# A change to a kernel

A Trainium2 kernel in raw Bass. Each change is traced through the code before it is run; then its result is given, and at the end why.

## The inputs

From the reference program:

~~~python
kernel_name = 'mk_xattn_ffn_d1_seqx_r8_3313d6'
~~~

The reference program's inputs, by name, type and shape:

~~~text
x: float32 [4, 256, 128]
ctx_1024: float32 [4, 256, 128]
L0_ffn_Wq: float32 [128, 128]
L0_ffn_bq: float32 [128]
L0_ffn_Wk: float32 [128, 128]
L0_ffn_bk: float32 [128]
L0_ffn_Wv: float32 [128, 128]
L0_ffn_bv: float32 [128]
L0_ffn_Wo: float32 [128, 128]
L0_ffn_bo: float32 [128]
L0_ffn_router_w: float32 [128, 1]
L0_ffn_router_b: float32 [1]
L0_ffn_W1: float32 [4, 128, 512]
L0_ffn_b1: float32 [4, 512]
L0_ffn_W2: float32 [4, 512, 128]
L0_ffn_b2: float32 [4, 128]
L0_ffn_ln1_g: float32 [128]
L0_ffn_ln1_b: float32 [128]
L0_ffn_ln2_g: float32 [128]
L0_ffn_ln2_b: float32 [128]
~~~

## The kernel

This version passes the check below. Parts that the changes do not touch are left out, as marked.

~~~python
from contextlib import ExitStack
import numpy as np
import concourse.bass as bass
from concourse import mybir
ALU = mybir.AluOpType
ACT = mybir.ActivationFunctionType
AX = mybir.AxisListType
F32 = mybir.dt.float32
F32R = mybir.dt.float32r
BF16 = mybir.dt.bfloat16
I32 = mybir.dt.int32
P = 128
B, S = 4, 256
TT = S // P
D = 128
H = 16
HD = D // H
G = 4
HG = H // G
TERMS = 3
HR = TERMS * HD
GR = HG * HR
VC = 32
NE = 4
FF = 512
FC = FF // P
# ... lines 27 to 120 stand in the diff
    with ExitStack() as ctx:
        def sb(name, shape, dt=F32):
            return ctx.enter_context(nc.sbuf_tensor(name, shape, dt))
        def bank(name):
            return ctx.enter_context(nc.psum_tensor(name, [P, 512], F32))
        def sem(name):
            return ctx.enter_context(nc.semaphore(name))
        xb = [sb(f"xb{b}", [P, TT, D]) for b in range(B)]
        cb = [sb(f"cb{b}", [P, TT, D]) for b in range(B)]
        wqkv = sb("wqkv", [P, 3 * D])
        bqkv = sb("bqkv", [P, 3 * D])
        wo = sb("wo", [P, D])
        bo_b = sb("bo_b", [P, D])
        rw_b = sb("rw_b", [P, D])
        rb_b = sb("rb_b", [P, 1])
        g1_b = sb("g1_b", [P, D])
        be1_b = sb("be1_b", [P, D])
        g2_b = sb("g2_b", [P, D])
        be2_b = sb("be2_b", [P, D])
        w1 = sb("w1", [P, NE, FF])
        w2 = sb("w2", [P, NE, FC, D])
        b1_rows = sb("b1_rows", [NE * FC, P])
        b1_cols = sb("b1_cols", [P, NE * FC])
        b2_3 = sb("b2_3", [TERMS, NE * D])
        ident = sb("ident", [P, P])
# ... lines 146 to 150 left out
        b2_part = sb("b2_part", [TERMS, 3, NE * D], BF16)
        b2_left = sb("b2_left", [TERMS, 2, NE * D])
        b2_sel = sb("b2_sel", [TERMS, 3])
        b2_pick = sb("b2_pick", [TERMS, 2, NE * D])
        b2_bf = sb("b2_bf", [TERMS, NE, D], BF16)
# ... lines 156 to 163 left out
        q_rows = [sb(f"q_rows{a}", [P, G, S], F32R) for a in range(3)]
        k_rows = [sb(f"k_rows{a}", [GR, G, S]) for a in range(3)]
        keys_bd = [sb(f"keys_blockdiag{a}", [P, G, HG, S], F32R) for a in range(3)]
        values = [sb(f"values{a}", [P, TT, H, VC]) for a in range(3)]
# ... lines 168 to 170 left out
        heads_t = sb("heads_t", [P, G, S])
        recip = sb("recip", [P, TT, H])
        att = sb("att", [P, TT, D])
        x1 = [sb(f"x1_{b}", [P, TT, D]) for b in range(B)]
        src = sb("src", [P, TT, D])
        src_bo = [sb(f"src_bo{b}", [P, TT, D]) for b in range(B)]
        src_t = sb("src_t", [P, S])
        qkv = sb("qkv", [P, TT, 3 * D])
        att_t = sb("att_t", [P, S])
        res = sb("res", [P, TT, D])
        res_g = sb("res_g", [P, TT, D])
        h = sb("h", [P, TT, D])
        h_t = [sb(f"h_t{k}", [P, S]) for k in range(2)]
# ... lines 184 to 190 left out
        chosen = sb("chosen", [P, 2, NE, TT])
# ... lines 192 to 200 left out
        x_in = [sem(f"x_in{b}") for b in range(B)]
        c_in = [sem(f"c_in{b}") for b in range(B)]
        w_in, wf_in = sem("w_in"), sem("wf_in")
# ... lines 204 to 209 left out
        st_full, st_done = sem("st_full"), sem("st_done")
        sm_full, sm_done = sem("sm_full"), sem("sm_done")
# ... lines 212 to 230 left out
        h_done = sem("h_done")
        gain_done = [sem(f"gain_done{k}") for k in range(4)]
        route = sem("route")
        acc_done = sem("acc_done")
# ... lines 235 to 240 left out
        W_ALL, WF_ALL = 16 * 14, 16 * 4
        CONST_V = 7 + 3
        ROUTE = TT + 5 + NE
# ... lines 244 to 249 left out
        def operands(n):
            a, b = SEQ[n]
# ... lines 252 to 255 left out
        def _(sp):
            for b in range(2):
                sp.dma_start(xb[b][:], xr[b]).then_inc(x_in[b], 16)
            for k, w in enumerate((Wq, Wk, Wv)):
                sp.dma_start(wqkv[:, k * D:(k + 1) * D], w).then_inc(w_in, 16)
            for k, v in enumerate((bq, bk, bv)):
                sp.dma_start(bqkv[:, k * D:(k + 1) * D], row(v)).then_inc(w_in, 16)
            sp.dma_start(wo[:], Wo).then_inc(w_in, 16)
            for t, v in ((bo_b, bo), (g1_b, g1), (be1_b, be1), (g2_b, g2), (be2_b, be2)):
                sp.dma_start(t[:], row(v)).then_inc(w_in, 16)
            sp.dma_start(rw_b[:], row(rw.rearrange("d a -> (d a)"))).then_inc(w_in, 16)
            sp.dma_start(rb_b[:], rb.rearrange("(a d) -> a d", a=1).to_broadcast([P, 1])).then_inc(w_in, 16)
            for b in range(2, B):
                sp.dma_start(cb[b][:], cr[b]).then_inc(c_in[b], 16)
                sp.dma_start(xb[b][:], xr[b]).then_inc(x_in[b], 16)
            sp.dma_start(b1_rows[:], b1.rearrange("e (c p) -> (e c) p", p=P)).then_inc(wf_in, 16)
            sp.dma_start(b2_3[:], b2.rearrange("e d -> (e d)").rearrange("(a n) -> a n", a=1)
                         .to_broadcast([TERMS, NE * D])).then_inc(wf_in, 16)
            sp.dma_start(w1[:], W1.rearrange("e d f -> d e f")).then_inc(wf_in, 16)
            sp.dma_start(w2[:], W2.rearrange("e (c p) d -> p e c d", p=P)).then_inc(wf_in, 16)
            for b in range(B):
                sp.wait_ge(out_done, (b + 1) * TT)
                sp.dma_start(outr[b], out_sb[:]).then_inc(stored, 16)
            sp.wait_ge(stored, 16 * B)
        @block.gpsimd
        def _(pool):
            pool.memset(ident[:], 0.0).then_inc(zeroed, 1)
# ... lines 283 to 285 left out
            pool.affine_select(out=ident[:], in_=ident[:], compare_op=ALU.not_equal, fill=1.0, base=0,
                               pattern=[[-1, P]], channel_multiplier=1).then_inc(consts, 1)
            def norm_scale(k, b):
                pool.wait_ge(ve[k], b + 1)
                pool.tensor_tensor(rstd[k][:], var_eps[k][:], half[:], ALU.pow).then_inc(rs[k], 1)
# ... lines 291 to 294 left out
            def keys_low(n):
                pool.wait_ge(k_hi_done, n + 1)
                low_part(k_tok[n % 3], operands(n)[0], 1, 0, k_tok_done)
            def queries_low(n):
                pool.wait_ge(q_hi_done, n + 1)
                low_part(q_tok[n % 3], operands(n)[1], 2, 0, q_tok_done)
            def blocks(n, gp):
                pool.wait_ge(st_done, ST_USE[("stacks", n, gp)] + 1)
                for hh in range(HG):
                    pool.tensor_scalar(keys_bd[n % 3][0:GR, 2 * gp:2 * gp + 2, hh, :],
                                       k_rows[n % 3][:, 2 * gp:2 * gp + 2, :],
                                       head_rows[0:GR, hh:hh + 1], 0.0, ALU.mult, ALU.add)\
                        .then_inc(kbd_done, 1)
            def window(job, kb):
                pool.wait_ge(st_done, ST_USE[("scores", job, 2 * kb + 1)] + 1)
                sign = 1 if kb == 0 else -1
                p = probs[:, job % 2, kb, :, P:2 * P] if kb == 0 else probs[:, job % 2, kb, :, 0:P]
                pool.affine_select(out=p, in_=p, compare_op=ALU.is_ge, fill=0.0, base=0,
                                   pattern=[[0, HG], [-sign, P]], channel_multiplier=sign).then_inc(tri_done, 1)
            def source_bias(b):
                pool.wait_ge(nm[1], (b + 1) * TT)
                pool.tensor_tensor(src_bo[b][:], src[:], wide(bo_b), ALU.add).then_inc(srcbo_done, 1)
                pool.tensor_tensor(x1_b2[b][:], x1[b][:], wide(be2_b), ALU.add).then_inc(x1b_done, 1)
            keys_low(0)
            norm_scale(0, 0)
# ... lines 320 to 322 left out
            for k, (lo, hi, n) in enumerate(edges):
# ... lines 324 to 329 left out
                pool.wait_ge(consts, k + 2)
            queries_low(0)
            norm_scale(0, 1)
            blocks(0, 0)
            pool.memset(mask_above[:], 0.0).then_inc(zeroed, 1)
            pool.memset(mask_below[:], 0.0).then_inc(zeroed, 1)
            pool.wait_ge(zeroed, 5)
            pool.affine_select(out=mask_above[:], in_=mask_above[:], compare_op=ALU.is_ge, fill=MASKED,
                               base=0, pattern=[[0, 2], [-1, P]], channel_multiplier=1).then_inc(consts, 1)
            pool.affine_select(out=mask_below[:], in_=mask_below[:], compare_op=ALU.is_ge, fill=MASKED,
                               base=0, pattern=[[0, 2], [1, P]], channel_multiplier=-1).then_inc(consts, 1)
            blocks(0, 1)
            keys_low(1)
            queries_low(1)
            pool.memset(b2_sel[:], 0.0).then_inc(zeroed, 1)
            pool.wait_ge(zeroed, 6)
# ... lines 346 to 375 stand in the diff
                dve.memset(values[k][:].rearrange("p t h c -> p (t h c)"), 0.0).then_inc(consts_v, 1)
            dve.wait_ge(consts_v, 3)
            for k in range(3):
                dve.memset(values[k][:, :, :, HD:HD + 1], 1.0).then_inc(consts_v, 1)
            def norm_stats(k, v, b):
                for t in range(TT):
                    dve.bn_stats(stats[k][:, t, :], v[:, t, :]).then_inc(bn[k], 1)
                dve.wait_ge(bn[k], (b + 1) * TT)
                for t in range(TT):
                    dve.bn_aggr(mean_var[k][:, t, :], stats[k][:, t, :]).then_inc(ag[k], 1)
                dve.wait_ge(ag[k], (b + 1) * TT)
                dve.tensor_scalar(var_eps[k][:], mean_var[k][:, :, 1], EPS, None, ALU.add).then_inc(ve[k], 1)
            def normalise(k, dst, v, b):
                dve.wait_ge(rs[k], b + 1)
                for t in range(TT):
                    dve.tensor_scalar(dst[:, t, :], v[:, t, :], mean_var[k][:, t, 0:1], rstd[k][:, t:t + 1],
                                      ALU.subtract, ALU.mult).then_inc(nm[k], 1)
            def gained(k, dst, v, gain):
                for t in range(TT):
                    dve.scalar_tensor_tensor(out=dst[:, t, :], in0=v[:, t, :], scalar=mean_var[k][:, t, 0:1],
                                             in1=gain[:], op0=ALU.subtract, op1=ALU.mult)\
                        .then_inc(gain_done[k], 1)
            def scaled(k, dst, v, shift, b, done):
                dve.wait_ge(gain_done[k], (b + 1) * TT)
                dve.wait_ge(rs[k], b + 1)
                for t in range(TT):
                    dve.scalar_tensor_tensor(out=dst[:, t, :], in0=v[:, t, :], scalar=rstd[k][:, t:t + 1],
                                             in1=shift[t], op0=ALU.mult, op1=ALU.add).then_inc(done, 1)
            def norm1_stats(b):
                dve.wait_ge(x_in[b], 16)
                norm_stats(0, xb[b], b)
            def norm1(b):
                if b >= 2:
                    dve.wait_ge(q_tok_done, SEQ.index((0, b - 2)) + 1)
                normalise(0, xn[b % 2], xb[b], b)
            norm1_stats(0)
            norm1(0)
            norm1_stats(1)
            dve.memset(mx_hi[:].rearrange("p a b c -> p (a b c)"), 0.0).then_inc(consts_v, 1)
            norm1(1)
            dve.wait_ge(consts, 3)
            for k in range(3):
                dve.tensor_copy(keys_bd[k][GR:P, :, :, :].rearrange("p g h s -> p g (h s)")
                                .rearrange("p g (h s) -> p g h s", s=S),
                                head_rows[GR:P, :].rearrange("p (u h o) -> p u h o", u=1, o=1)
                                .to_broadcast([P - GR, G, HG, S])).then_inc(consts_v, 1)
                if k == 0:
                    dve.tensor_copy(ident_b[:], ident[:]).then_inc(ident_b_done, 1)
                    dve.memset(ones_bf[:], 1.0).then_inc(ident_b_done, 1)
            def sm_wait(use):
                dve.wait_ge(sm_full, SM_USE[use] + 1)
                return SM[SM_USE[use] % SM_BANKS]
            def maximum(job, j):
                tile = sm_wait(("scores", job, j))
                dve.tensor_reduce(mx[:, job % 2, j // 2, 2 * (j % 2):2 * (j % 2) + 2],
                                  tile[:].rearrange("p (h k) -> p h k", k=S), AX.X, ALU.max)\
                    .then_inc(sm_done, 1)
            def minus_maxima(job):
                dve.wait_ge(sm_done, SM_USE[("scores", job, 3)] + 1)
                if job >= 2:
                    dve.wait_ge(st_full, ST_USE[("maxima", job - 2)] + 1)
                pairs = mx_hi[:, job % 2, :, GR:GR + 2 * HG].rearrange("p t (h s) -> p t h s", s=2)
                dve.tensor_scalar(pairs[:, :, :, 0].bitcast(F32R), mx[:, job % 2], -1.0, None, ALU.mult)\
                    .then_inc(mxh_done, 1)
                dve.wait_ge(mxh_done, job + 1)
                dve.scalar_tensor_tensor(out=pairs[:, :, :, 1].bitcast(F32R), in0=mx[:, job % 2], scalar=-1.0,
                                         in1=pairs[:, :, :, 0], op0=ALU.mult, op1=ALU.subtract)\
                    .then_inc(mxl_done, 1)
            def divide(n, t):
                tile = sm_wait(("back", n, t))[:].rearrange("p (h c) -> p h c", c=VC)
                dve.reciprocal(recip[:, t, :], tile[:, :, HD]).then_inc(recip_done, 1)
                dve.wait_ge(recip_done, n * TT + t + 1)
                dve.tensor_tensor(att[:, t, :].rearrange("p (h e) -> p h e", e=HD), tile[:, :, 0:HD],
                                  recip[:, t, :].rearrange("p (h o) -> p h o", o=1)
                                  .to_broadcast([P, H, HD]), ALU.mult).then_inc(sm_done, 1)
            def first_residual(b):
                dve.wait_ge(sm_done, SM_USE[("back", SEQ.index((0, b)), 1)] + 1)
                dve.tensor_tensor(x1[b][:], xb[b][:], att[:], ALU.add).then_inc(x1_done, 1)
                dve.wait_ge(x1_done, b + 1)
                norm_stats(1, x1[b], b)
            def source(b):
                if b:
                    dve.wait_ge(srcbo_done, b)
                normalise(1, src, x1[b], b)
            def add_bias(b, t):
                if b == 0:
                    dve.wait_ge(w_in, W_ALL)
                else:
                    n = SEQ.index((1, b - 1))
                    dve.wait_ge(v_done, n + 1)
                    dve.wait_ge(q_tok_done, n + 1)
                tile = sm_wait(("project", b, t))
                dve.tensor_tensor(qkv[:, t, :], tile[:, 0:3 * D], bqkv[:], ALU.add).then_inc(sm_done, 1)
            def second_residual(b, t):
                dve.wait_ge(srcbo_done, b + 1)
                tile = sm_wait(("out_project", b, t))
                dve.tensor_tensor(res[:, t, :], tile[:, 0:D], src_bo[b][:, t, :], ALU.add).then_inc(sm_done, 1)
            def router(b):
                dve.wait_ge(h_done, (b + 1) * TT)
# ... lines 475 to 488 left out
                dve.tensor_scalar(expert[:], key_fi[:], NE - 1, None, ALU.bitwise_and).then_inc(route, 1)
                dve.wait_ge(route, done + 7)
                for e in range(NE):
                    dve.tensor_scalar(chosen[:, b % 2, e, :], expert[:], float(e), None, ALU.is_equal)\
                        .then_inc(route, 1)
            def add_expert(b, e):
# ... lines 495 to 499 left out
                else:
                    dve.wait_ge(acc_done, b * 8 + 2 * e)
                base = h if e == 0 else acc
                for t in range(TT):
                    dve.scalar_tensor_tensor(out=acc[:, t, :], in0=Y[:, t * D:(t + 1) * D],
                                             scalar=chosen[:, b % 2, e, t:t + 1], in1=base[:, t, :],
                                             op0=ALU.mult, op1=ALU.add).then_inc(acc_done, 1)
            def setup_b2(part):
                if part == 0:
                    dve.wait_ge(wf_in, WF_ALL)
                    dve.wait_ge(consts, 6)
                else:
                    dve.wait_ge(b2_step, part)
                if part in (0, 2, 4):
                    left = b2_left[:, part // 2 - 1, :] if part else b2_3[:]
                    ins = dve.tensor_copy(b2_part[:, part // 2, :], left)
                elif part in (1, 3):
                    left = b2_left[:, 0, :] if part == 3 else b2_3[:]
                    ins = dve.tensor_tensor(b2_left[:, part // 2, :], left, b2_part[:, part // 2, :], ALU.subtract)
                elif part == 5:
                    ins = dve.tensor_scalar(b2_pick[:, 0, :], b2_part[:, 0, :], b2_sel[:, 0:1], None, ALU.mult)
                else:
                    to = b2_pick[:, 1, :] if part == 6 else b2_bf[:].rearrange("r e d -> r (e d)")
                    k = part - 5
                    ins = dve.scalar_tensor_tensor(out=to, in0=b2_part[:, k, :], scalar=b2_sel[:, k:k + 1],
                                                   in1=b2_pick[:, k - 1, :], op0=ALU.mult, op1=ALU.add)
                ins.then_inc(b2_step, 1)
            for s in range(LAST_STEP):
# ... lines 528 to 566 stand in the diff
                            norm_stats(3, acc, b)
                            gained(3, acc_g, acc, g2_b)
                            dve.wait_ge(x1b_done, b + 1)
                            if b:
                                dve.wait_ge(stored, b * 16)
                            scaled(3, out_sb, acc_g, [x1_b2[b][:, t, :] for t in range(TT)], b, out_done)
        @block.scalar
        def _(act):
            for b in range(2):
                act.dma_start(cb[b][:], cr[b]).then_inc(c_in[b], 16)
            def high_part(dst, v, slots, done):
                stack = dst[:].rearrange("p t (h s e) -> p t h s e", s=TERMS, e=HD)
                a, z = slots
                for t in range(TT):
                    ins = act.copy(stack[:, t, :, a:z + 1:z - a, :],
                                   by_head(v)[:, t].rearrange("p h (o e) -> p h o e", o=1)
                                   .to_broadcast([P, H, 2, HD]))
                ins.then_inc(done, 1)
            def keys_high(n):
                a, b = SEQ[n]
                if a == 0:
                    act.wait_ge(c_in[b], 16)
                else:
                    act.wait_ge(sm_done, SM_USE[("project", b, 1)] + 1)
                high_part(k_tok[n % 3], operands(n)[0], (0, 2), k_hi_done)
            def queries_high(n):
                a, b = SEQ[n]
                if a == 0:
                    act.wait_ge(nm[0], (b + 1) * TT)
                high_part(q_tok[n % 3], operands(n)[1], (0, 1), q_hi_done)
            def place_values(n):
                if n < 3:
                    act.wait_ge(consts_v, 3)
                else:
                    act.wait_ge(pv_done, G * (n - 2))
                act.copy(values[n % 3][:, :, :, 0:HD], by_head(operands(n)[2])).then_inc(v_done, 1)
            def st_wait(use):
                act.wait_ge(st_full, ST_USE[use] + 1)
                return ST[ST_USE[use] % ST_BANKS]
            def stacks(n, k):
                tile = st_wait(("stacks", n, k))
                dst = k_rows[n % 3][:, 2 * k:2 * k + 2, :] if k < 2 else \
                    q_rows[n % 3][0:GR, 2 * (k - 2):2 * (k - 2) + 2, :]
                act.copy(dst, tile[0:GR, :].rearrange("p (g s) -> p g s", s=S)).then_inc(st_done, 1)
            def small(dst, use, rows=slice(0, P), cols=S):
                act.copy(dst, st_wait(use)[rows, 0:cols]).then_inc(st_done, 1)
            def exps(job, j):
# ... lines 614 to 616 left out
                act.activation(probs[:, job % 2, j // 2, 2 * (j % 2):2 * (j % 2) + 2, :],
                               tile[:].rearrange("p (h q) -> p h q", q=S), ACT.Exp,
                               scale=SCALE2 if SEQ[job // G][0] else 1.0).then_inc(st_done, 1)
            def evacuate_heads(job):
                k = job % G // 2
# ... lines 622 to 624 left out
            def relu(b, u):
                if u >= 2:
                    act.wait_ge(down_done, b * 8 + (u - 1))
                tile = st_wait(("up", b, u))
                for c in range(2):
                    ins = act.activation(hid[:, u % 2, c, :], tile[:, c * S:(c + 1) * S], ACT.Relu,
                                         bias=b1_cols[:, 2 * u + c:2 * u + c + 1])
                ins.then_inc(st_done, 1)
            keys_high(0)
            queries_high(0)
            for s in range(-1, LAST_STEP):
                if s == 0:
                    place_values(0)
                    keys_high(1)
                    queries_high(1)
                    place_values(1)
# ... lines 641 to 671 stand in the diff
                n = ST_USE[use]
                if n >= ST_BANKS:
                    pe.wait_ge(st_done, n - ST_BANKS + 1)
                return ST[n % ST_BANKS]
            def sm_bank(use):
                n = SM_USE[use]
                if n >= SM_BANKS:
                    pe.wait_ge(sm_done, n - SM_BANKS + 1)
                return SM[n % SM_BANKS]
            def single(done, n):
                if n >= 1:
                    pe.wait_ge(done, n)
            def stacks(n, k):
                if k % 2 == 0:
                    pe.wait_ge(k_tok_done if k < 2 else q_tok_done, n + 1)
                tok = (k_tok if k < 2 else q_tok)[n % 3]
                tile = st_bank(("stacks", n, k))
                for g in range(2):
                    for t in range(TT):
                        c = (2 * (k % 2) + g) * GR
                        ins = pe.transpose(tile[0:GR, g * S + t * P:g * S + (t + 1) * P],
                                           tok[:, t, c:c + GR].bitcast(F32), ident[:])
                ins.then_inc(st_full, 1)
            def query_major(job, j):
                n, g = divmod(job, G)
                qt, pr = divmod(j, 2)
                if j == 0:
                    pe.wait_ge(st_done, ST_USE[("stacks", n, 2 + g // 2)] + 1)
# ... lines 700 to 704 left out
                if SEQ[n][0] == 0:
# ... lines 706 to 710 left out
            def turn_maxima(job):
                pe.wait_ge(mxl_done, job + 1)
                tile = st_bank(("maxima", job))
                for qt in range(TT):
                    ins = pe.transpose(tile[:, qt * P:(qt + 1) * P], mx_hi[:, job % 2, qt, :], ident[:])
                ins.then_inc(st_full, 1)
            def key_major(job, j):
                n, g = divmod(job, G)
                kb, pr = divmod(j, 2)
                if j == 0:
                    pe.wait_ge(st_done, ST_USE[("maxima", job)] + 1)
                tile = st_bank(("scores", job, j))
# ... lines 723 to 726 left out
                ins.then_inc(st_full, 1)
            def weigh(job, kb):
                n, g = divmod(job, G)
                if SEQ[n][0] == 0:
                    pe.wait_ge(tri_done, 2 * (FIRST_JOBS.index(job)) + kb + 1)
                pe.wait_ge(st_done, ST_USE[("scores", job, 2 * kb + 1)] + 1)
# ... lines 733 to 736 left out
                for hh in range(HG):
                    ins = pe.matmul(PO[VC * hh:VC * (hh + 1), (g % 2) * S:(g % 2 + 1) * S],
                                    values[n % 3][:, kb, HG * g + hh, :], probs[:, job % 2, kb, hh, :],
                                    start=(kb == 0), stop=(kb == TT - 1))
                if kb == TT - 1:
                    ins.then_inc(pv_done, 1)
            def back(n, t):
                pe.wait_ge(po_done, 2 * n + 2)
                tile = sm_bank(("back", n, t))
                for g in range(G):
                    ins = pe.transpose(tile[:, g * P:(g + 1) * P], heads_t[:, g, t * P:(t + 1) * P],
                                       ident[:])
                ins.then_inc(sm_full, 1)
            def turn_small(v, use):
                tile = st_bank(use)
                for t in range(TT):
                    ins = pe.transpose(tile[:, t * P:(t + 1) * P], v[:, t, :], ident[:])
                ins.then_inc(st_full, 1)
            def project(lhs, rhs, width, t, of, use):
                pe.wait_ge(st_done, ST_USE[of] + 1)
                pe.matmul(sm_bank(use)[:, 0:width], lhs[:, t * P:(t + 1) * P], rhs[:], start=True, stop=True)\
# ... lines 758 to 764 stand in the diff
                    f = (2 * (u % 2) + c) * P
                    ins = pe.matmul(tile[:, c * S:(c + 1) * S], w1[:, e, f:f + P], h_t[b % 2][:], start=True, stop=True)
                ins.then_inc(st_full, 1)
            def down(b, u):
                e = u // 2
                if u % 2 == 0:
                    single(acc_done, b * 8 + 2 * e)
                    pe.matmul(Y[:, 0:TT * D], ones_bf[:],
                              b2_bf[:, e, :].rearrange("r (o d) -> r o d", o=1).to_broadcast([TERMS, TT, D]),
                              start=True, stop=False, skip_group_check=True)
                pe.wait_ge(st_done, ST_USE[("up", b, u)] + 1)
                for c in range(2):
                    for t in range(TT):
                        ins = pe.matmul(Y[:, t * D:(t + 1) * D], hid[:, u % 2, c, t * P:(t + 1) * P],
                                        w2[:, e, 2 * (u % 2) + c, :], start=False,
                                        stop=(u % 2 == 1 and c == 1), skip_group_check=True)
                ins.then_inc(down_done, 1)
            pe.wait_ge(consts, 1)
            for s in range(-1, LAST_STEP):
                if s == 0:
                    pe.wait_ge(consts, 5)
                    pe.wait_ge(ident_b_done, 2)
                    pe.wait_ge(consts_v, 8)
                if s == 2:
                    pe.wait_ge(consts_v, CONST_V)
# ... lines 790 to 828 stand in the diff
                            if q == 1 and b == 0:
                                pe.wait_ge(b2_step, 8)
                            down(b, q - 1)
_INS = ["x", "ctx_1024"] + ["L0_ffn_" + n for n in (
    "Wq", "bq", "Wk", "bk", "Wv", "bv", "Wo", "bo", "router_w", "router_b", "W1", "b1", "W2", "b2",
    "ln1_g", "ln1_b", "ln2_g", "ln2_b")]
def kernel(**inputs):
    import concourse.bacc as bacc
    from concourse.bass_utils import run_bass_kernel_spmd
    nc = bacc.Bacc("TRN2", target_bir_lowering=False, num_devices=1)
    arrays, args = {}, []
    for name in _INS:
        a = np.ascontiguousarray(inputs[name])
        arrays[f"in_{name}"] = a
        args.append(nc.dram_tensor(f"in_{name}", a.shape, mybir.dt.from_np(a.dtype), kind="ExternalInput").ap())
    args.append(nc.dram_tensor("out_0", (B, S, D), F32, kind="ExternalOutput").ap())
# ... lines 845 to 847 left out
~~~

## The check

Each version is built for the chip and then run in the instruction-level simulator with its race detector on. The run must end, and the outputs must be finite and agree with the reference within bounds. A version can fail by a data race, a semaphore race, a deadlock, NaN or inf, wrong values, a read of memory that it has not written, or a refusal by the build. The simulator fills memory that was never written with NaN and refuses most reads of bytes that still belong to an earlier tile. The race detector takes semaphore waits and drains, with what follows from them, as order. Queue order serves between TensorE's matmuls and transposes, except in the row-tile case below; on another engine it does not order a compute instruction's write after an earlier compute instruction's read, whatever the distance. It also counts as data races, when nothing orders them, two engines on one PSUM bank and 32-partition quadrant, reads included; two matmuls from different row tiles of one tiling mode into one bank and quadrant; and two Pool instructions in which different Q7 cores both read or both write the same 16 partitions, the cores being counted from each operand's start partition. A wait on an engine's compute instruction covers its earlier compute instructions. Most reads of SBUF or PSUM bytes last written under another tensor's name are refused, padding included.

## Change 1, to the kernel above

~~~diff
--- before.py
+++ after.py
@@ -27,94 +27,98 @@
 EPS = 1e-5
 MASKED = -1.0e30
 SCALE2 = float(HD) ** -0.5
-LAST_STEP = 46
 SEQ = [(0, 0), (0, 1), (0, 2), (1, 0), (0, 3), (1, 1), (1, 2), (1, 3)]
 N = len(SEQ)
 JOBS = G * N
 FIRST = [G * SEQ.index((0, b)) for b in range(B)]
 SECOND = [G * SEQ.index((1, b)) for b in range(B)]
-def place_stacks():
-    at = {}
+def plan():
+    when = {}
+    def due(piece, step, slot, *which):
+        when.setdefault(piece, {}).setdefault((step + slot // 4, slot % 4), []).append(which)
     for n, (a, b) in enumerate(SEQ):
         start = G * n
+        tight = a == 1 and start - FIRST[b] == 3 * G
+        if n >= 2:
+            high = (FIRST[b] + 9, 3) if a else (start - 5, 1)
+            due("keys_high", *high, n)
+            due("queries_high", high[0], high[1] + 1, n)
+            due("place_values", *max((high[0] + (high[1] + 2) // 4, (high[1] + 2) % 4), (G * (n - 2) + 3, 0)), n)
+            due("keys_low", high[0], high[1] + 1, n)
+            due("queries_low", high[0], high[1] + 2, n)
         if n == 0:
-            spots = [(-1, 0), (-1, 1), (-1, 2), (-1, 3)]
+            turned = (-4, -3, -2, -1)
         elif n == 1:
-            spots = [(1, 1), (1, 3), (2, 1), (2, 3)]
-        elif a == 1 and start - FIRST[b] <= 12:
-            spots = [(start - 1, 0), (start - 1, 1), (start - 1, 2), (start - 1, 3)]
+            turned = (-11, -9, -7, -5)
+        elif tight:
+            turned = (-5, -4, -3, -2)
         else:
-            spots = [(start - 3, 1), (start - 3, 3), (start - 2, 1), (start - 2, 3)]
-        for k, spot in enumerate(spots):
-            at.setdefault(spot, []).append((n, k))
-    return at
-def place_experts():
-    at = {}
-    spots = {
-        0: [(23 + q, 2) for q in range(8)] + [(31, 0)],
-        1: [(31 + q // 2, 1 + 2 * (q % 2)) for q in range(9)],
-        2: [(35 + (q + 1) // 2, 1 + 2 * ((q + 1) % 2)) for q in range(9)],
-        3: [(39 + (q + 2) // 2, 1 + 2 * (q % 2)) for q in range(9)],
-    }
-    for b, of_batch in spots.items():
-        for q, spot in enumerate(of_batch):
-            at.setdefault(spot, []).append((b, q))
-    return at
-STACKS_AT = place_stacks()
-EXPERTS_AT = place_experts()
-def batch_at(starts, step, offset):
-    return starts.index(step - offset) if step - offset in starts else None
+            turned = (-11, -9, -7, -5)
+        for k, slot in enumerate(turned):
+            due("stacks", start, slot, n, k)
+        if n:
+            for gp in range(2):
+                due("blocks", start, (-4, -2)[gp] if tight else (-8, -4)[gp], n, gp)
+        for t in range(TT):
+            due("back", start + 7, 2 + t, n, t)
+    for b in range(B):
+        f, g = FIRST[b], SECOND[b]
+        if b >= 2:
+            due("norm1_stats", f - 7, 0, b)
+            due("scale", f - 6, 0, 0, b)
+            due("norm1", f - 6, 1, b)
+        due("scale", f + 8, 0, 1, b)
+        due("source", f + 8, 1, b)
+        due("source_bias", f + 9, 0, b)
+        due("src_t", f + 8, 3, b)
+        for t in range(TT):
+            due("project", f + 9, 1 + t, b, t)
+            due("out_project", g + 8, 2 + t, b, t)
+        due("att_t", g + 8, 0, b)
+        due("scale", g + 9, 0, 2, b)
+        due("h", g + 9, 1, b)
+        due("h_t", g + 10, 0, b)
+        due("router", g + 10, 0, b)
+        for q in range(2 * NE + 1):
+            step, slot = {
+                0: (22, 2 + 4 * q),
+                1: (30, 1 + 2 * q),
+                2: (34, 3 + 2 * q),
+                3: (39, 1 + 2 * q),
+            }[b]
+            due("experts", step, slot, b, q)
+            if q and q % 2 == 0:
+                due("expert_sum", step, slot + 1, b, q // 2 - 1)
+                if q == 2 * NE:
+                    due("scale", step, slot + 1, 3, b)
+    due("b1", 14, 2)
+    for part in range(8):
+        due("b2", 14, part, part)
+    return when
+PLAN = plan()
+LAST_STEP = 1 + max(step for spots in PLAN.values() for step, _ in spots)
+def due(piece, step, slot):
+    return PLAN[piece].get((step, slot), [])
 def number(uses):
     return {use: k for k, use in enumerate(uses)}
-BACK, SRC_T, PROJECT = 7, 9, 10
-ATT_T, OUT_PROJECT, H_T = 8, 9, 11
 def st_uses():
     for s in range(-1, LAST_STEP):
         for slot in range(4):
-            yield from (("stacks", n, k) for n, k in STACKS_AT.get((s, slot), []))
-            if slot == 0 and (b := batch_at(FIRST, s, SRC_T)) is not None:
-                yield ("src", b)
-            if slot == 0 and (b := batch_at(SECOND, s, H_T)) is not None:
-                yield ("h", b)
+            for piece in ("stacks", "src_t", "att_t", "h_t", "b1"):
+                yield from ((piece, *which) for which in due(piece, s, slot))
             if 0 <= s - 2 < JOBS:
                 yield ("scores", s - 2, slot)
             if slot == 1 and 0 <= s - 1 < JOBS:
                 yield ("maxima", s - 1)
-            if slot == 2 and (b := batch_at(SECOND, s, ATT_T)) is not None:
-                yield ("att", b)
-            if slot == 2 and s == B1_STEP:
-                yield ("b1",)
-            yield from (("up", b, q) for b, q in EXPERTS_AT.get((s, slot), []) if q < 2 * NE)
+            yield from (("up", b, q) for b, q in due("experts", s, slot) if q < 2 * NE)
 def sm_uses():
     for s in range(LAST_STEP):
         for slot in range(4):
             if s < JOBS:
                 yield ("scores", s, slot)
-            if slot >= 2:
-                n, g = divmod(s - BACK, G)
-                if g == 0 and 0 <= n < N:
-                    yield ("back", n, slot - 2)
-            else:
-                if (b := batch_at(FIRST, s, PROJECT)) is not None:
-                    yield ("project", b, slot)
-                if (b := batch_at(SECOND, s, OUT_PROJECT)) is not None:
-                    yield ("out_project", b, slot)
-B1_STEP = 14
+            for piece in ("back", "project", "out_project"):
+                yield from ((piece, *which) for which in due(piece, s, slot))
 FIRST_JOBS = [j for j in range(JOBS) if SEQ[j // G][0] == 0]
-STEP_OF_STACK = {use: spot[0] for spot, of in STACKS_AT.items() for use in of}
-HIGH_STEP = {n: FIRST[b] + PROJECT if a else G * n - 5 for n, (a, b) in enumerate(SEQ) if n >= 2}
-def later(spot, slots):
-    s, slot = spot
-    return s + (slot + slots) // 4, (slot + slots) % 4
-def place_sums():
-    at = {}
-    for spot, parts in EXPERTS_AT.items():
-        for b, q in parts:
-            if q and q % 2 == 0:
-                at.setdefault(later(spot, 1), []).append((b, q // 2 - 1))
-    return at
-EXPERT_SUM_AT = place_sums()
-FINISH_STEP = [next(s for (s, _), of in EXPERT_SUM_AT.items() if (b, NE - 1) in of) for b in range(B)]
 ST_USE, SM_USE = number(st_uses()), number(sm_uses())
 ST_BANKS = SM_BANKS = 3
 def build(nc, x, ctx_in, Wq, bq, Wk, bk, Wv, bv, Wo, bo, rw, rb, W1, b1, W2, b2, g1, be1, g2, be2, out):
@@ -346,30 +350,21 @@
             pool.affine_select(out=b2_sel[:], in_=b2_sel[:], compare_op=ALU.not_equal, fill=1.0, base=0,
                                pattern=[[-1, 3]], channel_multiplier=1).then_inc(consts, 1)
             for s in range(LAST_STEP):
-                if (n := s // G + 2) < N and s % G == 2 and SEQ[n][0] == 0 and n >= 2:
-                    norm_scale(0, SEQ[n][1])
-                if (b := batch_at(FIRST, s, BACK + 1)) is not None:
-                    norm_scale(1, b)
-                if (b := batch_at(SECOND, s, OUT_PROJECT + 1)) is not None:
-                    norm_scale(2, b)
-                if 0 <= s - 2 < JOBS and SEQ[(s - 2) // G][0] == 0:
-                    window(s - 2, 0)
-                    window(s - 2, 1)
-                if (b := batch_at(FIRST, s, BACK + 2)) is not None:
-                    if b == 0:
-                        pool.wait_ge(w_in, W_ALL)
-                    source_bias(b)
-                for n in range(2, N):
-                    if s == HIGH_STEP[n]:
+                for slot in range(4):
+                    for k, b in due("scale", s, slot):
+                        norm_scale(k, b)
+                    for n, in due("keys_low", s, slot):
                         keys_low(n)
+                    for n, in due("queries_low", s, slot):
                         queries_low(n)
-                for n in range(1, N):
-                    for gp in range(2):
-                        if s == STEP_OF_STACK[(n, gp)] + (gp if STEP_OF_STACK[(n, 0)] == STEP_OF_STACK[(n, 1)] else 0):
-                            blocks(n, gp)
-                for b in range(B):
-                    if s == FINISH_STEP[b]:
-                        norm_scale(3, b)
+                    for n, gp in due("blocks", s, slot):
+                        blocks(n, gp)
+                    if slot % 2 == 1 and 0 <= s - 2 < JOBS and SEQ[(s - 2) // G][0] == 0:
+                        window(s - 2, slot // 2)
+                    for b, in due("source_bias", s, slot):
+                        if b == 0:
+                            pool.wait_ge(w_in, W_ALL)
+                        source_bias(b)
         @block.vector
         def _(dve):
             for k in range(3):
@@ -528,39 +523,35 @@
                 for slot in range(4):
                     if s < JOBS:
                         maximum(s, slot)
-                    if slot == 3 and s < JOBS:
-                        minus_maxima(s)
-                    if slot >= 2:
-                        n, g = divmod(s - BACK, G)
-                        if g == 0 and 0 <= n < N:
-                            divide(n, slot - 2)
-                            if slot == 3 and SEQ[n][0] == 0:
-                                first_residual(SEQ[n][1])
-                    else:
-                        if (b := batch_at(FIRST, s, PROJECT)) is not None:
-                            add_bias(b, slot)
-                        if (b := batch_at(SECOND, s, OUT_PROJECT)) is not None:
-                            second_residual(b, slot)
-                            if slot == 1:
-                                dve.wait_ge(sm_done, SM_USE[("out_project", b, 1)] + 1)
-                                norm_stats(2, res, b)
-                                gained(2, res_g, res, g1_b)
-                    if slot == 0:
-                        if (b := batch_at(FIRST, s, BACK + 1)) is not None:
-                            source(b)
-                        if (b := batch_at(SECOND, s, OUT_PROJECT + 1)) is not None:
-                            if b:
-                                dve.wait_ge(acc_done, (b - 1) * 8 + 2)
-                            scaled(2, h, res_g, [be1_b[:]] * TT, b, h_done)
-                        if (n := s // G + 2) < N and s % G == 1 and SEQ[n][0] == 0:
-                            norm1_stats(SEQ[n][1])
-                    if slot == 1 and (n := s // G + 2) < N and s % G == 2 and SEQ[n][0] == 0:
-                        norm1(SEQ[n][1])
-                    if slot == 3 and (b := batch_at(SECOND, s, H_T)) is not None:
+                        if slot == 3:
+                            minus_maxima(s)
+                    for n, t in due("back", s, slot):
+                        divide(n, t)
+                        if t == TT - 1 and SEQ[n][0] == 0:
+                            first_residual(SEQ[n][1])
+                    for b, t in due("project", s, slot):
+                        add_bias(b, t)
+                    for b, t in due("out_project", s, slot):
+                        second_residual(b, t)
+                        if t == TT - 1:
+                            dve.wait_ge(sm_done, SM_USE[("out_project", b, t)] + 1)
+                            norm_stats(2, res, b)
+                            gained(2, res_g, res, g1_b)
+                    for b, in due("source", s, slot):
+                        source(b)
+                    for b, in due("norm1_stats", s, slot):
+                        norm1_stats(b)
+                    for b, in due("norm1", s, slot):
+                        norm1(b)
+                    for b, in due("h", s, slot):
+                        if b:
+                            dve.wait_ge(acc_done, (b - 1) * 8 + 2)
+                        scaled(2, h, res_g, [be1_b[:]] * TT, b, h_done)
+                    for b, in due("router", s, slot):
                         router(b)
-                    if 0 <= (part := 4 * (s - B1_STEP) + slot) < 8:
+                    for part, in due("b2", s, slot):
                         setup_b2(part)
-                    for b, e in EXPERT_SUM_AT.get((s, slot), []):
+                    for b, e in due("expert_sum", s, slot):
                         add_expert(b, e)
                         if e == NE - 1:
                             dve.wait_ge(acc_done, b * 8 + 8)
@@ -641,31 +632,30 @@
                 if s - 4 >= 0 and (s - 4) % 2 == 1 and s - 4 < JOBS:
                     evacuate_heads(s - 4)
                 for slot in range(4):
-                    for n, k in STACKS_AT.get((s, slot), []):
+                    for n, k in due("stacks", s, slot):
                         stacks(n, k)
-                    if slot == 0 and (b := batch_at(FIRST, s, SRC_T)) is not None:
-                        small(src_t[:], ("src", b))
-                    if slot == 0 and (b := batch_at(SECOND, s, H_T)) is not None:
-                        small(h_t[b % 2][:], ("h", b))
+                    for b, in due("src_t", s, slot):
+                        small(src_t[:], ("src_t", b))
+                    for b, in due("att_t", s, slot):
+                        small(att_t[:], ("att_t", b))
+                    for b, in due("h_t", s, slot):
+                        small(h_t[b % 2][:], ("h_t", b))
+                    if due("b1", s, slot):
+                        small(b1_cols[:], ("b1",), cols=NE * FC)
                     if 0 <= s - 2 < JOBS:
                         exps(s - 2, slot)
                     if slot == 1 and 0 <= s - 1 < JOBS:
                         n, g = divmod(s - 1, G)
                         small(q_rows[n % 3][GR:P, g, :], ("maxima", s - 1), rows=slice(GR, P))
-                    if slot == 2 and (b := batch_at(SECOND, s, ATT_T)) is not None:
-                        small(att_t[:], ("att", b))
-                    if slot == 2 and s == B1_STEP:
-                        small(b1_cols[:], ("b1",), cols=NE * FC)
-                    for b, q in EXPERTS_AT.get((s, slot), []):
+                    for b, q in due("experts", s, slot):
                         if q < 2 * NE:
                             relu(b, q)
-                    for n in range(2, N):
-                        if (s, slot) == (HIGH_STEP[n], 1):
-                            keys_high(n)
-                        if (s, slot) == (HIGH_STEP[n], 2):
-                            queries_high(n)
-                        if (s, slot) == (HIGH_STEP[n], 3):
-                            place_values(n)
+                    for n, in due("keys_high", s, slot):
+                        keys_high(n)
+                    for n, in due("queries_high", s, slot):
+                        queries_high(n)
+                    for n, in due("place_values", s, slot):
+                        place_values(n)
         @block.tensor
         def _(pe):
             def st_bank(use):
@@ -758,7 +748,7 @@
                     .then_inc(sm_full, 1)
             def up(b, u):
                 if u == 0:
-                    pe.wait_ge(st_done, ST_USE[("h", b)] + 1)
+                    pe.wait_ge(st_done, ST_USE[("h_t", b)] + 1)
                 tile = st_bank(("up", b, u))
                 e = u // 2
                 for c in range(2):
@@ -790,39 +780,36 @@
                 for slot in range(4):
                     if 0 <= s < JOBS:
                         query_major(s, slot)
-                    if slot >= 2:
-                        n, g = divmod(s - BACK, G)
-                        if g == 0 and 0 <= n < N:
-                            back(n, slot - 2)
-                    else:
-                        if (b := batch_at(FIRST, s, PROJECT)) is not None:
-                            if b == 0:
-                                pe.wait_ge(w_in, W_ALL)
-                            project(src_t, wqkv, 3 * D, slot, ("src", b), ("project", b, slot))
-                        if (b := batch_at(SECOND, s, OUT_PROJECT)) is not None:
-                            project(att_t, wo, D, slot, ("att", b), ("out_project", b, slot))
-                    for n, k in STACKS_AT.get((s, slot), []):
+                    for n, t in due("back", s, slot):
+                        back(n, t)
+                    for b, t in due("project", s, slot):
+                        if b == 0:
+                            pe.wait_ge(w_in, W_ALL)
+                        project(src_t, wqkv, 3 * D, t, ("src_t", b), ("project", b, t))
+                    for b, t in due("out_project", s, slot):
+                        project(att_t, wo, D, t, ("att_t", b), ("out_project", b, t))
+                    for n, k in due("stacks", s, slot):
                         stacks(n, k)
-                    if slot == 0 and (b := batch_at(FIRST, s, SRC_T)) is not None:
+                    for b, in due("src_t", s, slot):
                         pe.wait_ge(nm[1], (b + 1) * TT)
-                        turn_small(src, ("src", b))
-                    if slot == 0 and (b := batch_at(SECOND, s, H_T)) is not None:
+                        turn_small(src, ("src_t", b))
+                    for b, in due("att_t", s, slot):
+                        pe.wait_ge(sm_done, SM_USE[("back", SEQ.index((1, b)), 1)] + 1)
+                        turn_small(att, ("att_t", b))
+                    for b, in due("h_t", s, slot):
                         pe.wait_ge(h_done, (b + 1) * TT)
-                        turn_small(h, ("h", b))
+                        turn_small(h, ("h_t", b))
+                    if due("b1", s, slot):
+                        pe.wait_ge(wf_in, WF_ALL)
+                        pe.transpose(st_bank(("b1",))[:, 0:NE * FC], b1_rows[:],
+                                     ident[0:NE * FC, 0:NE * FC]).then_inc(st_full, 1)
                     if 0 <= s - 2 < JOBS:
                         key_major(s - 2, slot)
                     if slot == 1 and 0 <= s - 1 < JOBS:
                         turn_maxima(s - 1)
-                    if slot == 2 and (b := batch_at(SECOND, s, ATT_T)) is not None:
-                        pe.wait_ge(sm_done, SM_USE[("back", SEQ.index((1, b)), 1)] + 1)
-                        turn_small(att, ("att", b))
-                    if slot == 2 and s == B1_STEP:
-                        pe.wait_ge(wf_in, WF_ALL)
-                        pe.transpose(st_bank(("b1",))[:, 0:NE * FC], b1_rows[:],
-                                     ident[0:NE * FC, 0:NE * FC]).then_inc(st_full, 1)
                     if slot % 2 == 1 and 0 <= s - 3 < JOBS:
                         weigh(s - 3, slot // 2)
-                    for b, q in EXPERTS_AT.get((s, slot), []):
+                    for b, q in due("experts", s, slot):
                         if q < 2 * NE:
                             up(b, q)
                         if q > 0:
~~~

### Trace

1. Hunks, in order.
- Constants: placement tables become `plan()` and `due(...)`; `LAST_STEP` is derived; ST uses are renamed `src_t`, `att_t`, `h_t`.
- Pool: scale, low parts, `blocks`, `window` and `source_bias` go per slot.
- Vector: divide, bias, residual, source, h, router and sums go by `due`.
- Scalar: ST evacuations are reordered, high parts and `place_values` moved.
- Tensor: `up` waits on the renamed use; the loop goes by `due`.

2. Does the plan build? FIRST=[0,4,8,16], SECOND=[12,20,24,28]; the tight ones are n=3 and n=7. Negative slots floor properly: n=1, -11 gives (1,1). n=0 gives step -1, slots 0..3. Every piece queried is a key, and `due("b1", 14, 2)` stores `()` in a list, which is truthy and yields `("b1",)`. The last spot is expert 3, q=8: 39 plus slot 17 gives (43,1), with its sum and scale at (43,2), so LAST_STEP=44. The last attention work is `evacuate_heads(31)` at 35. All work is covered.

3. Do ring numbers match issue order? `st_uses` yields stacks, src_t, att_t, h_t, b1, scores, maxima, up. PE issues stacks, src_t, att_t, h_t, b1, `key_major`, `turn_maxima`, `up`; the scalar loop evacuates in the same order. `sm_uses` yields scores, back, project, out_project; PE and Vector both follow it. At (14,2) b1 now precedes scores on both sides. Ring indices agree.

4. Key and query preparation. Starts of `keys_high`: n=2 (3,1), 3 (9,3), 4 (11,1), 5 (13,3), 6 (17,3), 7 (25,3), so counters grow in n order. `keys_high(3)` waits `sm_done` of project(0,1), which Vector does at (9,2). PE's project there needs `st_done` of src_t from (8,3). The scalar engine has evacuated every use through (9,3) before blocking, so the ring cannot stall that project.
Pool's `keys_low(3)` is at (10,0) and `queries_low(3)` at (10,1). `stacks(3,0)` at (10,3) waits `k_tok_done` 4 and `stacks(3,2)` at (11,1) waits `q_tok_done` 4, both earlier. n=7 repeats this at (26,0), (26,1), (26,3), (27,1).

5. `place_values` waits `pv_done >= G*(n-2)`. For n=5 the max picks (15,0); 12 is reached by `weigh(11,1)` at (14,3). n=6 goes to (19,0), with 16 reached at (18,3). n=3 sits at (10,1), with 4 reached at step 6. n=7 at (26,1) needs 20, reached at (22,3). No forward wait.

6. Is qkv overwritten early, now that project is one step sooner? `add_bias(1,0)` is at (13,1) and waits `v_done` and `q_tok_done` 4, produced by (10,1). b=2 at (17,1) waits 6: values at (15,0), queries at (14,1). b=3 at (25,1) waits 7: (19,0) and (18,1). The waits cover the earlier key reads on the Scalar and Pool queues, and they are reachable.

7. Blocks. Non-tight now run at (start-2,0) and (start-1,0); tight at (start-1,0) and (start-1,2). For n=3, gp 1 at (11,2) waits `stacks(3,1)` at (11,0). The overwritten `keys_bd[0]` was last read by `key_major(3)` at step 5; the transposes of stacks(3) follow it on PE, and `st_done` carries that to Pool. `k_rows[0]` is rewritten only after PE met `k_tok_done` 4, which follows Pool's reads in `blocks(0)`. Both hazards are covered. `kbd_done` grows in n order and ends before step 4n each time.

8. First-layer chain, b=0: residual at (7,3) gives `ve[1]`; Pool scale (8,0); `source` (8,1); src_t (8,3) waits `nm[1]` 2; source_bias (9,0); project (9,1),(9,2). Pool directly before (8,0) has `window(5,1)`, fed by scores at (7,3). Can `source(1)` at (12,1) overwrite src under PE's transpose? Vector already waited `sm_full` of project(0), issued after that transpose, and `srcbo_done` covers Pool's read.
Windows stay in kb order at slots 1 and 3, as `tri_done` counts. `weigh(8,0)` at (11,1) needs Pool (10,1), which is behind only waits met by (10,0).

9. Norm1: b=3 statistics at (9,0), scale (10,0), `norm1` (10,1); `queries_high(4)` at (11,2) needs `nm[0]` 8. Scale comes first in Pool's slot, ahead of `keys_low(3)`, so it is not held by it.

10. Second chain, b=0: back(3,1) at (19,3), att_t (20,0) with its `sm_done` wait kept, out_project (20,2),(20,3), scale (21,0), h (21,1), h_t and router (22,0), `up(0,0)` (22,2). For b=1, h at (29,1) waits `acc_done` 2 from (24,3); b=2 at (33,1) waits 10 from (31,2); b=3 at (37,1) waits 18 from (36,0). All are past points on Vector's own queue, so no self-block.

11. Experts overlap at the b=0/1 boundary: `up(1,0)` at (30,1) precedes `down(0,7)` at (30,2). Does `relu(1,0)`, which has no `down_done` wait, overwrite `hid[0]` too soon? Its reader `down(0,6)` was issued at (29,2), before `up(1,0)`; the `st_full` wait covers it. `relu(1,1)` follows `up(1,1)` at (30,3), after `down(0,7)`.
`down(1,0)` at (30,3) waits `acc_done` 8, from the Vector sum also at (30,3). That sum needs `down(0,7)`, already issued, and PE's `query_major(30,3)`, issued earlier in the slot. Its normalisation needs Pool's scale at (30,3), which needs only `ve[3]`. No cycle. b=1 ends (34,1), b=2 runs (34,3) to (38,3), b=3 starts (39,1).

12. `h_t[0]` is rewritten at (34,0) after `up(0,7)` at (29,2); `h_t[1]` at (38,0) after `up(1,7)` at (33,3). `chosen[0]` is rewritten at (34,0) after its last use at (30,3), with route and norm waits between. The opening lines of `router` and of `add_expert` are left out; the order of their calls per batch is unchanged.

13. b2 parts stay at steps 14 and 15; PE's `b2_step` 8 wait falls at (23,2). Operands and tensors are unchanged, so no legality question arises.

14. No fault was found. The riskiest access is `relu(1,0)` writing `hid` across the batch overlap, closed by `tile = st_wait(("up", b, u))`. The forecast is a pass, with residual doubt over the left-out waits.

Verdict before the run: it passes the check (chance of passing: 88 in 100).

### Result

The version passed the check.

## Why change 1 passed

A near version deadlocked:

~~~text
DeadlockException: Deadlock detected!
simulate(): machine quiescent with 36 timeline(s) still parked — deadlock:
  core 0 I-1509: parked on SemWait { wait: SyncWait { sync_type: semaphore, id: 121, ant_name: Some("pv_done"), wait_mode: sem_ge_imm, wait_value: Some(12), wait_reg: None }, receive_overhead_ns: 8 }
  core 0 I-260: parked on SemWait { wait: SyncWait { sync_type: semaphore, id: 132, ant_name: Some("ve1"), wait_mode: sem_ge_imm, wait_value: Some(3), wait_reg: None }, receive_overhead_ns: 35 }
[cut]
~~~

From that version to this one:

~~~diff
--- before.py
+++ after.py
@@ -44,5 +44,5 @@
             due("keys_high", *high, n)
             due("queries_high", high[0], high[1] + 1, n)
-            due("place_values", high[0], high[1] + 2, n)
+            due("place_values", *max((high[0] + (high[1] + 2) // 4, (high[1] + 2) % 4), (G * (n - 2) + 3, 0)), n)
             due("keys_low", high[0], high[1] + 1, n)
             due("queries_low", high[0], high[1] + 2, n)
~~~

The weakest place is `place_values(5)`. Its queue must meet `act.wait_ge(pv_done, G * (n - 2))`, that is 12, the value in the near version's message. The twelfth increment comes from `weigh(11, 1)`, which PE issues at (14,3).

Placed at `high[1] + 2`, as in the near version, `place_values(5)` falls at (14,1). The scalar engine then stops after evacuating scores(12,1) and maxima(13). PE's next bank uses are b1, scores(12,2), stacks(4,3) and scores(12,3). With `ST_BANKS` 3, the fourth waits in `st_bank` for an `st_done` that only the blocked scalar engine can give, and `weigh(11, 1)` stands behind it on PE. That is a cycle. The `ve1` wait for 3 is likely downstream: Pool waits for a later Vector statistic.

The `max(..., (G * (n - 2) + 3, 0))` moves n=5 to (15,0) and n=6 from (18,1) to (19,0), after the weighs at (14,3) and (18,3). All evacuations through slot 3 then precede the wait.

The old kernel used `(HIGH_STEP[n], 3)`, (14,3) for n=5, behind `exps` of that slot, so PE could reach `weigh`.

The rule, from the code: an in-order queue must not wait on work needing that queue's own later evacuations.

On a chip. No chip run of this version is shown, and a pass in the simulator leaves that open.

The trace in hindsight. The forecast was right. Step 5 decided it: "For n=5 the max picks (15,0); 12 is reached by `weigh(11,1)` at (14,3)" is the exact line that separates this version from the deadlocked one. It did not list n=4, which holds too: (11,3) needs 8, given by `weigh(7,1)` at (10,3). Step 14 named the `hid` overlap as riskiest, while the near version's fault lay in the placement of step 5. Step 2 is wrong in one detail that does not matter: `evacuate_heads(31)` at 35 is not the last attention work, since `back(7, 1)` falls at (35,3) and `out_project(3, 1)` at (36,3), both well before `LAST_STEP` 44. Step 12 touched left-out lines of `router` and `add_expert`; the pass settles, in the simulator, the doubt over left-out waits that step 14 kept.

To carry over. When a schedule change moves a wait to an earlier slot of an in-order queue that also frees a bank ring, count the ring uses the producer must issue before the awaited increment and compare them with the number of banks.
